# A change to a kernel

A Trainium2 kernel in raw Bass. Each change is traced through the code before it is run; then its result is given, and at the end why.

## The inputs

From the reference program:

~~~python
kernel_name = 'mk_adj_ffn_d1_adj_256_9159a9'
~~~

The reference program's inputs, by name, type and shape:

~~~text
x: float32 [8, 2048, 256]
adj: int32 [2048, 2048]
L0_gnn_W: float32 [256, 256]
L0_gnn_a: float32 [512, 1]
L0_ffn_router_w1: float32 [256, 128]
L0_ffn_router_b1: float32 [128]
L0_ffn_router_w2: float32 [128, 6]
L0_ffn_router_b2: float32 [6]
L0_ffn_expert_w1: float32 [6, 256, 256]
L0_ffn_expert_b1: float32 [6, 256]
L0_ffn_expert_w2: float32 [6, 256, 256]
L0_ffn_expert_b2: float32 [6, 256]
L0_ffn_expert_w3: float32 [6, 256, 256]
L0_ffn_expert_b3: float32 [6, 256]
~~~

## The kernel

This version passes the check below. Parts that the changes do not touch are left out, as marked.

~~~python
from contextlib import ExitStack
import numpy as np
import concourse.bass as bass
from concourse import mybir
ALU = mybir.AluOpType
ACT = mybir.ActivationFunctionType
AX = mybir.AxisListType
RMAX = bass.bass_isa.ReduceOp.max
F32 = mybir.dt.float32
F32R = mybir.dt.float32r
BF16 = mybir.dt.bfloat16
U8 = mybir.dt.uint8
I32 = mybir.dt.int32
U32 = mybir.dt.uint32
P = 128
BATCH, NODES, FEAT = 8, 2048, 256
TOKENS = BATCH * NODES
KF = FEAT // P
TILES = TOKENS // P
BT = NODES // P
GT = 2
GROUPS = TILES // GT
BG = BT // GT
GW = GT * P
EXPERTS, LAYERS, RH = 6, 3, 128
# ... lines 26 to 36 stand in the diff
OUT_ROWS = TOKENS + CHUNK
CH = 4
NC = BT // CH
SLOTS = 2 * BT - CH
AHEAD = BG - 1
CENTER = 60.0
SLOPE = 0.2
EPS = 1e-5
SW = 2 * FEAT + 2
def at_least(eng, sem, value):
    if not (isinstance(value, int) and value <= 0):
        eng.wait_ge(sem, value)
def waits_apart(eng, passed, *waits):
    for sem, v in waits:
        at_least(eng, sem, v)
    eng.sem_inc(passed, 1)
def project_stage(nc, t, A):
    with ExitStack() as ctx:
        def sb(name, shape, dt):
            return ctx.enter_context(nc.sbuf_tensor(name, shape, dt))
        def sem(name):
            return ctx.enter_context(nc.semaphore(name))
# ... lines 59 to 77 left out
        raw = sb("adj_raw", [P, 2, NODES], I32)
# ... lines 79 to 90 left out
        ps_T = ctx.enter_context(nc.psum_tensor("ps_T", [P, 2, KF, GW], F32))
        ps_h = ctx.enter_context(nc.psum_tensor("ps_h", [P, 2, GT, 512], F32))
        ps_deg = ctx.enter_context(nc.psum_tensor("ps_deg", [P, BT, 2], F32))
        ps_misc = ctx.enter_context(nc.psum_tensor("ps_misc", [P, 512], F32))
# ... lines 95 to 101 left out
        whi_ready = sem("whi_ready")
        wlo_ready = sem("wlo_ready")
# ... lines 104 to 111 left out
        xhi_ready = sem("xhi_ready")
        xlo_ready = sem("xlo_ready")
# ... lines 114 to 138 left out
        def _(sp):
# ... lines 140 to 142 left out
            def batch(b):
                for u in range(BG):
# ... lines 145 to 147 left out
                    if u % 4 == 0:
                        k = b * 2 + u // 4
                        at_least(sp, adj_halves, (k - 1) * 2)
                        sp.dma_start(raw[:, u // 4, :], A["adjT"][k]).then_inc(adj_in[u // 4], 16)
# ... lines 152 to 158 left out
        def _(pool):
            pool.memset(t.ident[:, :], 0.0).then_inc(ident_zero, 1)
# ... lines 161 to 165 left out
            def batch(b):
                for s in range(2):
                    k = b * 2 + s
                    waits_apart(pool, adj_passed, (adj_in[s], (b + 1) * 16), (deg_counted, k - 1))
                    pool.tensor_scalar(adj_bf[:, s, :], raw[:, s, :], 0.0, None, ALU.is_gt).then_inc(adj_halves, 1)
# ... lines 171 to 176 left out
        def _(pe):
            def transposes(n, s):
                at_least(pe, xlo_ready, n - 1)
                pe.wait_ge(xn_ready, (n + 1) * GT)
                for k in range(KF):
                    for u in range(GT):
                        last = pe.transpose(ps_T[:, s, k, u * P:(u + 1) * P], xn[:, s, u, k * P:(k + 1) * P],
                                            t.ident[:, :])
                last.then_inc(transposed, 1)
            def project(n, s):
                at_least(pe, scores_copied, n - 1)
                pe.wait_ge(xlo_ready, n + 1)
                for u in range(GT):
                    for i, (l, r) in enumerate([(xT_hi, w_hi), (xT_hi, w_lo), (xT_lo, w_hi)]):
                        for k in range(KF):
                            last = pe.matmul(ps_h[:, s, u, 0:FEAT + 2], l[:, s, k, u * P:(u + 1) * P], r[:, k, :],
                                             start=(i == 0 and k == 0), stop=(i == 2 and k == KF - 1))
                last.then_inc(h_ready, 1)
            def count(b, s):
                k = b * 2 + s
                pe.wait_ge(adj_halves, 2 * k + 1)
                for i in range(BT):
                    last = pe.matmul(ps_deg[:, i, :], adj_bf[:, s, i * P:(i + 1) * P], ones[:, :],
                                     start=(isinstance(b, int) and s == 0 and i == 0), stop=True,
                                     skip_group_check=True)
                last.then_inc(deg_counted, 1)
# ... lines 203 to 212 left out
            pe.wait_ge(wlo_ready, 1)
# ... lines 214 to 216 left out
            for k in range(KF):
                last = pe.matmul(ps_misc[0:BATCH, 0:FEAT], bsum[:, k, :], w[:, k, 0:FEAT],
                                 start=(k == 0), stop=(k == KF - 1))
            last.then_inc(hsum_ready, 1)
            pe.wait_ge(s1_ready, 1)
            pe.wait_ge(hmean_ready, 1)
            pe.transpose(ps_misc[:, 0:TILES], s1[:, :], t.ident[:, :]).then_inc(s1T_ready, 1)
        @block.scalar
        def _(act):
            act.wait_ge(consts, 2)
            def rows(n, s):
                act.wait_ge(meanvar_ready, (n + 1) * GT)
                act.activation(std[:, s, :], meanvar[:, s, :, 1], ACT.Sqrt, bias=eps[:, 0:1]).then_inc(std_ready, 1)
            def split(n, s):
                act.wait_ge(transposed, n + 1)
                at_least(act, h_ready, n - 1)
                for k in range(KF):
                    last = act.activation(xT_hi[:, s, k, :], ps_T[:, s, k, :], ACT.Copy,
                                          accum_out=xsum[:, n, k:k + 1])
                last.then_inc(xhi_ready, 1)
            def save(n, s, n2):
                act.wait_ge(h_ready, n + 1)
                at_least(act, h_saved[s], n2 * 16)
                act.activation(hsb[:, s, :, :], ps_h[:, s, :, 0:FEAT], ACT.Copy).then_inc(h_copied, 1)
# ... lines 241 to 257 left out
            act.activation(t.col_neg[:, :], rel[:, :], ACT.Exp, scale=SLOPE).then_inc(exps_ready, 1)
# ... lines 259 to 265 left out
        def _(dve):
            dve.wait_ge(weights_in, 32)
            for s in range(2):
                for k in range(KF):
                    last = dve.tensor_tensor_reduce(junk[:, s, k, :], w[:, k, 0:FEAT], arow[:, s, :], 1.0, 0.0, ALU.mult,
# ... lines 271 to 276 left out
            def moments(n, s, n2):
# ... lines 278 to 280 left out
                waits_apart(dve, stats_passed, (stats_ready, (n + 1) * GT))
                for u in range(GT):
                    dve.bn_aggr(meanvar[:, s, u, :], stats[:, s, u, :]).then_inc(meanvar_ready, 1)
            def normalise(n, s):
# ... lines 285 to 288 left out
                for u in range(GT):
                    dve.tensor_scalar(xn[:, s, u, :], xin[:, s, u, :], meanvar[:, s, u, 0:1], rstd[:, s, u:u + 1],
                                      ALU.subtract, ALU.mult).then_inc(xn_ready, 1)
            def split(n, s):
                dve.wait_ge(xhi_ready, n + 1)
                at_least(dve, h_ready, n - 1)
                dve.tensor_tensor(xT_lo[:, s, :, :], ps_T[:, s, :, :], xT_hi[:, s, :, :].bitcast(F32), ALU.subtract
                                  ).then_inc(xlo_ready, 1)
# ... lines 297 to 308 left out
            dve.wait_ge(xhi_ready, GROUPS)
# ... lines 310 to 315 left out
            dve.tensor_scalar(t.neg_s2[:, :], s2, -1.0, None, ALU.mult).then_inc(tail, 1)
            dve.wait_ge(deg_counted, BT)
            dve.tensor_scalar(t.alone[:, :], ps_deg[:, :, 0], 0.0, None, ALU.is_equal).then_inc(tail, 1)
            dve.wait_ge(hsum_ready, 1)
            dve.tensor_scalar(hmean[:, :], ps_misc[0:BATCH, 0:FEAT], 1.0 / NODES, None, ALU.mult).then_inc(hmean_ready, 1)
# ... lines 321 to 326 left out
            dve.tensor_tensor(of_batch(rel), s2.rearrange("p (b t) -> p b t", b=BATCH), peak, ALU.subtract).then_inc(tail, 1)
            dve.tensor_tensor(of_batch(q), score[:, :, 0].rearrange("p (b t) -> p b t", b=BATCH), peak, ALU.add).then_inc(tail, 1)
            dve.wait_ge(tail, 4)
            dve.tensor_scalar(relc[:, :], rel[:, :], CENTER, None, ALU.add).then_inc(exp_in, 1)
            dve.tensor_scalar(qs[:, :], q[:, :], SLOPE, None, ALU.mult).then_inc(tail, 1)
            dve.tensor_scalar(qc[:, :], q[:, :], -CENTER, None, ALU.add).then_inc(tail, 1)
# ... lines 333 to 335 left out
            dve.tensor_tensor(qs[:, :], qs[:, :], top[:, :], ALU.subtract).then_inc(tail, 1)
            dve.wait_ge(tail, 8)
            dve.tensor_tensor(qc[:, :], qc[:, :], top[:, :], ALU.subtract).then_inc(exp_in, 1)
# ... lines 339 to 342 left out
            for i, col in enumerate((t.col_pos, t.col_neg)):
                dve.tensor_tensor(t.col_parts[:, :, i, 1], col[:, :], t.col_parts[:, :, i, 0].bitcast(F32),
                                  ALU.subtract).then_inc(tail, 1)
def attend_stage(nc, t, A):
    with ExitStack() as ctx:
        def sb(name, shape, dt):
            return ctx.enter_context(nc.sbuf_tensor(name, shape, dt))
        def sem(name):
            return ctx.enter_context(nc.semaphore(name))
        def psum(name, shape):
            return ctx.enter_context(nc.psum_tensor(name, shape, F32))
# ... lines 354 to 358 left out
        hin = sb("hin", [P, GT, FEAT], F32)
# ... lines 360 to 452 left out
        zero_saved = sem("zero_saved")
# ... lines 454 to 457 left out
        def pipeline(eng, body, start=0):
# ... lines 459 to 472 left out
        def half(n, s):
            return (n - s) // 2 if isinstance(n, int) else (n - s) // 2
        @block.sync
        def _(sp):
# ... lines 477 to 481 left out
            def load_h(m):
                at_least(sp, lo_ready, m * 2 * GT)
                sp.dma_start(hin[:, :, :], A["h"][m]).then_inc(h_in, 16)
            load_h(0)
            with sp.Fori(1, AHEAD) as m:
                load_h(m)
            def body(n, s, ahead):
                if runs(n):
                    at_least(sp, mp_ready, (n - 1) * BT)
                    sp.dma_start(s1row[:, s, :], A["s1_rows"][n].to_broadcast([P, GW])).then_inc(s1_in[s], 16)
                    if not isinstance(n, int) or n >= 2:
# ... lines 493 to 500 left out
                if runs(n):
                    if not isinstance(n, int) or n >= 2:
                        sp.wait_ge(x1_saved[s], half(n, s) * 16)
                        sp.wait_ge(xn_ready, (n - 1) * GT)
                    sp.dma_start(xres[:, s, :, :], A["x"][n]).then_inc(xr_in[s], 16)
            pipeline(sp, body)
            for s in range(2):
                sp.wait_ge(x1_saved[s], GROUPS // 2 * 16)
# ... lines 509 to 517 stand in the diff
            pool.memset(ones[:, :], 1.0).then_inc(const_zero, 1)
            pool.memset(logits[:, :, :], -3.0e38).then_inc(const_zero, 1)
            pool.iota(iota_e[:, :], [[1, EXPERTS]], base=0, channel_multiplier=0,
                      allow_small_or_imprecise_dtypes=True).then_inc(const_zero, 1)
            pool.iota(rank[:, 1, 1, 1, :], [[STRIDE, EXPERTS]], base=0, channel_multiplier=0,
                      allow_small_or_imprecise_dtypes=True).then_inc(const_zero, 1)
            pool.iota(xrow[:, 1, :, C_TOKEN], [[P, GT]], base=-GW, channel_multiplier=1,
# ... lines 525 to 528 left out
            def body(n, s, ahead):
                if runs(n):
                    for c in range(NC):
                        r = slice(c * CH, (c + 1) * CH)
                        pool.wait_ge(adj_ready, n * NC + c + 1)
                        pool.wait_ge(mp_ready, n * BT + (c + 1) * CH)
                        pool.tensor_tensor(mask_neg[:, r, :], mask_neg[:, r, :].bitcast(F32),
                                           mask_pos[:, r, :].bitcast(F32), ALU.subtract).then_inc(mm_ready, 1)
                if runs(n, 3):
                    m = n - 3
                    o = 1 - s
                    waits_apart(pool, pos_passed, (pos_ready, m + 1))
                    for u in range(GT):
                        for k in range(TOPK):
                            pool.indirect_dma_start(
                                A["lists"], bass.IndirectOffsetOnAxis(ap=pos[:, o, u, k:k + 1].bitcast(U32), axis=0),
                                xrow[:, o, u, :], None, bounds_check=LIST_ROWS - 1).then_inc(scattered[o], 16)
            pipeline(pool, body)
            for s in range(2):
                pool.wait_ge(scattered[s], GROUPS // 2 * 16 * GT * TOPK)
        @block.tensor
        def _(pe):
            def attend(n, c):
# ... lines 552 to 558 left out
                for u in range(GT):
                    if c == 0:
                        at_least(pe, att_ready, (n - 1) * GT + u + 1)
                    for j in range(c * CH, (c + 1) * CH):
                        slot = (n // BG * BT + c * CH) % SLOTS + j % CH
                        for i, (mask, acc) in enumerate(((mask_pos, u_pos[u]), (mask_neg, u_neg[u]))):
                            st = mask[:, j, u * P:(u + 1) * P]
                            pe.matmul(acc[:, 0:FEAT + 2], st, scaled[:, slot, i, 0:FEAT + 2], start=(j == 0), stop=False,
                                      skip_group_check=True)
                            last = pe.matmul(acc[:, 0:FEAT], st, scaled[:, slot, i, FEAT + 2:SW], start=False,
                                             stop=(j == BT - 1), skip_group_check=True)
                    if u == 1:
                        last.then_inc(masks_used, 1)
                    if u == 0 and c == NC - 1:
                        last.then_inc(u_ready, 1)
            def turn_rows(m, s):
                pe.wait_ge(xn_ready, (m + 1) * GT)
                at_least(pe, xT_copied, m)
                for k in range(KF):
                    for u in range(GT):
                        last = pe.transpose(ps_xT[:, k, u * P:(u + 1) * P], xrow[:, s, u, k * P:(k + 1) * P],
                                            t.ident[:, :])
                last.then_inc(xT_ready, 1)
            def router_hidden(m):
                pe.wait_ge(xT_copied, m + 1)
                at_least(pe, rh_copied, m)
                for k in range(KF):
                    last = pe.matmul(ps_rh[:, 0:GW], wr1[:, k, :], xT[:, k, :], start=(k == 0), stop=(k == KF - 1))
                last.then_inc(rh_ready, 1)
            def router_logits(m):
                pe.wait_ge(rh_copied, m + 1)
                at_least(pe, route, (m - 1) * STEPS + R_LOGITS)
                for u in range(GT):
                    last = pe.matmul(lg[:, u, 0:EXPERTS], rh[:, u * P:(u + 1) * P], wr2[:, :], start=(u == 0),
                                     stop=True, skip_group_check=True)
                last.then_inc(logits_ready, 1)
            def count_ranks(m):
                pe.wait_ge(sel_ready, m + 1)
                for i, w in enumerate((tri, ones)):
                    last = pe.matmul(ps_rk[:, i * GT * EXPERTS:(i + 1) * GT * EXPERTS], w[:, :],
                                     sel[:, :, :], start=(i == 0), stop=True, skip_group_check=True)
                last.then_inc(rank_ready, 1)
# ... lines 601 to 620 left out
        def _(act):
            act.wait_ge(const_zero, 6)
            act.wait_ge(small_in, 64)
            def scale(m):
                act.wait_ge(h_in, (m + 1) * 16)
                for u in range(GT):
                    slot = (m * GT + u) % SLOTS
                    for i, col in enumerate((t.col_pos, t.col_neg)):
                        act.activation(scaled[:, slot, i, 0:FEAT], hin[:, u, :], ACT.Copy,
                                       scale=col[:, bass.ds(m * GT + u, 1)]).then_inc(hi_ready, 1)
                act.activation(scaled[:, bass.ds(m * GT % SLOTS, GT), :, FEAT:FEAT + 2],
                               t.col_parts[:, bass.ds(m * GT, GT), :, :].bitcast(F32), ACT.Copy).then_inc(parts_ready, 1)
# ... lines 633 to 639 left out
            def body(n, s, ahead):
# ... lines 641 to 646 left out
                if runs(n, 1):
                    m = n - 1
                    for u in range(GT):
# ... lines 650 to 654 left out
                        act.activation(att[:, u, :], u_pos[u][:, 0:FEAT + 2], ACT.Copy,
                                       scale=t.row_pos[:, bass.ds(m * GT + u, 1)]).then_inc(v_ready, 1)
# ... lines 657 to 659 left out
                if runs(n, 2):
                    act.wait_ge(xT_ready, n - 2 + 1)
                    act.activation(xT[:, :, :], ps_xT[:, :, :], ACT.Copy).then_inc(xT_copied, 1)
# ... lines 663 to 675 left out
                if runs(n, 2):
                    act.wait_ge(rh_ready, n - 2 + 1)
                    act.activation(rh[:, :], ps_rh[:, 0:GW], ACT.Relu, bias=br1[:, 0:1]).then_inc(rh_copied, 1)
# ... lines 679 to 681 left out
                if runs(n, 1):
                    act.wait_ge(meanvar_ready, (m + 1) * GT)
                    act.activation(std[:, :], meanvar[:, :, 1], ACT.Sqrt, bias=eps[:, 0:1]).then_inc(std_ready, 1)
            pipeline(act, body)
        @block.vector
        def _(dve):
            def scale(m):
# ... lines 689 to 698 left out
            def masks_of(n, s):
                def mask(j):
                    if not runs(n):
                        return
                    if j == 0:
                        dve.wait_ge(s1_in[s], (half(n, s) + 1) * 16)
# ... lines 705 to 711 left out
            def take_out(m, s, u):
                dve.wait_ge(v_ready, m * GT + u + 1)
                dve.scalar_tensor_tensor(att[:, u, :], u_neg[u][:, 0:FEAT + 2], t.row_neg[:, bass.ds(m * GT + u, 1)],
                                         att[:, u, :], ALU.mult, ALU.add).then_inc(att_ready, 1)
            def finish_a(m, s, mask):
                tile = (m % BG) * GT
                dve.wait_ge(att_ready, (m + 1) * GT)
                dve.tensor_tensor(den[:, :], att[:, :, FEAT], att[:, :, FEAT + 1], ALU.add).then_inc(den_ready, 1)
                dve.wait_ge(hm_in[s], (half(m, s) + 1) * 16)
                for u in range(GT):
                    dve.scalar_tensor_tensor(att[:, u, 0:FEAT], hmean[:, s, :], t.alone[:, bass.ds(tile + u, 1)],
                                             att[:, u, 0:FEAT], ALU.mult, ALU.add).then_inc(mean_added, 1)
                dve.wait_ge(den_ready, m + 1)
                dve.tensor_tensor(den1[:, :], den[:, :], t.alone[:, bass.ds(tile, GT)], ALU.add).then_inc(den1_ready, 1)
# ... lines 726 to 733 left out
            def residual(m, s):
                dve.wait_ge(elu_ready, m + 1)
                dve.wait_ge(xr_in[s], (half(m, s) + 1) * 16)
                dve.scalar_tensor_tensor(xres[:, s, :, :], expo[:, :, :], -1.0, xres[:, s, :, :], ALU.add, ALU.add
                                         ).then_inc(x1_ready, 1)
            def moments(m, s):
# ... lines 740 to 742 left out
                waits_apart(dve, stats_passed, (stats_ready, (m + 1) * GT))
                for u in range(GT):
                    dve.bn_aggr(meanvar[:, u, :], stats[:, u, :]).then_inc(meanvar_ready, 1)
            def normalise(m, s, mask):
# ... lines 747 to 751 left out
                for u in range(GT):
                    dve.tensor_scalar(xrow[:, s, u, 0:FEAT], xres[:, s, u, :], meanvar[:, u, 0:1], rstd[:, u:u + 1],
                                      ALU.subtract, ALU.mult).then_inc(xn_ready, 1)
# ... lines 755 to 758 left out
            def choose(m, s, mask):
# ... lines 760 to 765 left out
                waits_apart(dve, route_passed, (route, m * STEPS + R_LOGITS))
# ... lines 767 to 769 left out
                waits_apart(dve, route_passed, (route, m * STEPS + R_BEST1))
# ... lines 771 to 786 left out
                dve.tensor_tensor(sel[:, :, :], chosen[:, :, 0, :], chosen[:, :, 1, :], ALU.add).then_inc(sel_ready, 1)
# ... lines 788 to 874 left out
            dve.memset(hin[:, :, :], 0.0).then_inc(zero_ready, 1)
            dve.wait_ge(route, GROUPS * STEPS)
            dve.tensor_copy(t.ends[:, :], rank[:, 1, 1, 1, :]).then_inc(counts_ready, 1)
def pad_stage(nc, t):
    with ExitStack() as ctx:
# ... lines 880 to 883 left out
        def _(pool):
            pool.memset(t.pad[:, :, :], 0.0).then_inc(pad_zero, 1)
            pool.wait_ge(pad_zero, 1)
            pool.iota(t.pad[:, :, C_TOKEN], [[1, CU]], base=TOKENS, channel_multiplier=CU,
                      allow_small_or_imprecise_dtypes=True).then_inc(pad_ready, 1)
            pool.wait_ge(pad_ready, 1)
def expert_stage(nc, t, A):
    with ExitStack() as ctx:
        def sb(name, shape, dt):
            return ctx.enter_context(nc.sbuf_tensor(name, shape, dt))
        def sem(name):
            return ctx.enter_context(nc.semaphore(name))
        def psum(name, shape):
            return ctx.enter_context(nc.psum_tensor(name, shape, F32))
# ... lines 898 to 917 stand in the diff
        counts = sb("counts", [P, EXPERTS], F32)
        more = sb("more", [P, EXPERTS, TOKENS // CHUNK], F32)
        chunks = sb("chunks", [P, EXPERTS], F32)
        upto = sb("upto", [P, EXPERTS], F32)
        passed = sb("passed", [P, CHUNKS, EXPERTS], F32)
        passed_n = sb("passed_n", [P, CHUNKS, EXPERTS], F32)
        owner = sb("owner", [P, CHUNKS], F32)
        before = sb("before", [P, CHUNKS], F32)
        offset = sb("offset", [P, CHUNKS], F32)
        base = sb("base", [P, CHUNKS], F32)
        owner5 = sb("owner5", [P, CHUNKS], F32)
# ... lines 929 to 940 stand in the diff
        plan_ready = sem("plan_ready")
        pads_saved = sem("pads_saved")
        rows_in = [sem(f"rows_in{i}") for i in range(2)]
        cur_ready = sem("cur_ready")
        bias_ready = sem("bias_ready")
        x_turned = sem("x_turned")
        xhi_ready = sem("xhi3_ready")
        xlo_ready = sem("xlo3_ready")
        z_ready = sem("z_ready")
        relu_ready = sem("relu_ready")
        ahi_ready = sem("ahi_ready")
        alo_ready = sem("alo_ready")
        first_ready = sem("first_ready")
        weight_ready = sem("weight_ready")
        token_ready = sem("token_ready")
        out_ready = sem("out_ready")
# ... lines 957 to 988 stand in the diff
                sp.dma_start(A["lists"][bass.ds(end, CHUNK), :].rearrange("(p u) f -> p u f", p=P), t.pad[:, :, :]
# ... lines 990 to 1002 stand in the diff
            pool.iota(iota_m[:, :], [[CHUNK, TOKENS // CHUNK]], base=0, channel_multiplier=0,
                      allow_small_or_imprecise_dtypes=True).then_inc(consts, 1)
            pool.iota(iota_c[:, :], [[1, CHUNKS]], base=0, channel_multiplier=0,
                      allow_small_or_imprecise_dtypes=True).then_inc(consts, 1)
# ... lines 1007 to 1095 stand in the diff
            def next_step(v, ins):
                ins.then_inc(plan, 1)
                dve.wait_ge(plan, v)
            dve.wait_ge(consts, 3)
            next_step(1, dve.tensor_tensor(counts[:, :], t.ends[:, :], starts[:, :], ALU.subtract))
            next_step(2, dve.tensor_tensor(
                more[:, :, :], counts[:, :].unsqueeze(2).to_broadcast([P, EXPERTS, TOKENS // CHUNK]),
                iota_m[:, :].unsqueeze(1).to_broadcast([P, EXPERTS, TOKENS // CHUNK]), ALU.is_gt))
            next_step(3, dve.tensor_reduce(chunks[:, :], more[:, :, :], AX.X, ALU.add))
            next_step(4, dve.tensor_copy(upto[:, 0:1], chunks[:, 0:1]))
            for e in range(1, EXPERTS):
                next_step(4 + e, dve.tensor_tensor(upto[:, e:e + 1], upto[:, e - 1:e], chunks[:, e:e + 1], ALU.add))
            wide = [P, CHUNKS, EXPERTS]
            next_step(10, dve.tensor_tensor(passed[:, :, :], iota_c[:, :].unsqueeze(2).to_broadcast(wide),
                                            upto[:, :].unsqueeze(1).to_broadcast(wide), ALU.is_ge))
            next_step(11, dve.tensor_tensor(passed_n[:, :, :], passed[:, :, :],
                                            chunks[:, :].unsqueeze(1).to_broadcast(wide), ALU.mult))
            next_step(12, dve.tensor_reduce(owner[:, :], passed[:, :, :], AX.X, ALU.add))
            next_step(13, dve.tensor_reduce(before[:, :], passed_n[:, :, :], AX.X, ALU.add))
            next_step(14, dve.tensor_tensor(offset[:, :], iota_c[:, :], before[:, :], ALU.subtract))
            next_step(15, dve.tensor_scalar(offset[:, :], offset[:, :], float(CHUNK), None, ALU.mult))
            next_step(16, dve.scalar_tensor_tensor(base[:, :], owner[:, :], float(STRIDE), offset[:, :], ALU.mult, ALU.add))
            next_step(17, dve.tensor_scalar(base[:, :], base[:, :], float(IDLE), None, ALU.min))
            next_step(18, dve.tensor_scalar(owner5[:, :], owner[:, :], float(EXPERTS - 1), None, ALU.min))
            next_step(19, dve.tensor_copy(base_i[:, :], base[:, :]))
            next_step(20, dve.tensor_copy(ends_i[:, :], t.ends[:, :]))
# ... lines 1122 to 1172 stand in the diff
def build(nc, A):
    with ExitStack() as ctx:
        def sb(name, shape, dt):
            return ctx.enter_context(nc.sbuf_tensor(name, shape, dt))
        k = Kept()
        k.ident = sb("ident", [P, P], F32)
        k.ends = sb("ends", [P, EXPERTS], F32)
# ... lines 1180 to 1192 left out
        k.pad = sb("pad", [P, CU, ROW], F32)
        pad_stage(nc, k)
        expert_stage(nc, k, A)
_INS = [("x", (TOKENS, FEAT), F32), ("adjT", (NODES, NODES), I32), ("L0_gnn_W", (FEAT, FEAT), F32),
# ... lines 1197 to 1200 left out
def kernel(**inputs):
# ... lines 1202 to 1208 left out
        args[name] = nc.dram_tensor(name, shape, dt, kind="ExternalInput").ap()
    out = nc.dram_tensor("out", (OUT_ROWS, FEAT), F32, kind="ExternalOutput").ap()
    tokens = "(n u p) f -> n p u f"
    A = {
        "x": args["x"].rearrange(tokens, u=GT, p=P),
        "adjT": args["adjT"].rearrange("(k p) i -> k p i", p=P),
        "W": args["L0_gnn_W"], "a": args["L0_gnn_a"], "out": out,
# ... lines 1216 to 1223 stand in the diff
        "b2": args["L0_ffn_expert_b2"], "b3": args["L0_ffn_expert_b3"],
        "lists": nc.dram_tensor("lists", (LIST_ROWS, ROW), F32, kind="Internal").ap(),
        "h": nc.dram_tensor("h", (GROUPS, P, GT, FEAT), F32, kind="Internal").ap(),
    }
    s1 = nc.dram_tensor("s1_rows", (TOKENS,), F32, kind="Internal").ap()
    A["s1_save"] = s1.rearrange("(t p) -> t p", p=P)
    A["s1_rows"] = s1.rearrange("(n one i) -> n one i", one=1, i=GW)
# ... lines 1231 to 1233 left out
    return r.results[0]["out"][:TOKENS].reshape(BATCH, NODES, FEAT)
~~~

## The check

Each version is built for the chip and then run in the instruction-level simulator with its race detector on. The run must end, and the outputs must be finite and agree with the reference within bounds. A version can fail by a data race, a semaphore race, a deadlock, NaN or inf, wrong values, a read of memory that it has not written, or a refusal by the build. The simulator fills memory that was never written with NaN and refuses most reads of bytes that still belong to an earlier tile.

## Change 1, to the kernel above

~~~diff
--- before.py
+++ after.py
@@ -26,11 +26,11 @@
 TOPK = 2
 ROW = FEAT + 4
 C_W2, C_DW, C_TOKEN, C_FIRST = range(FEAT, ROW)
-CHUNK = 1024
+CHUNK = 512
 CU = CHUNK // P
-HALF = 512
-HU = HALF // P
-CHUNKS = TOPK * TOKENS // CHUNK + EXPERTS - 1
+PAIR = 2
+TURNS = -(-(TOPK * TOKENS // CHUNK + EXPERTS - 1) // PAIR)
+CHUNKS = TURNS * PAIR
 STRIDE = TOKENS + CHUNK
 IDLE = EXPERTS * STRIDE
 LIST_ROWS = IDLE + CHUNK
@@ -509,9 +509,7 @@
             sp.wait_ge(zero_ready, 1)
             sp.dma_start(A["out_pad"], hin[:, :, :]).then_inc(zero_saved, 16)
             sp.dma_start(A["out_pad2"], hin[:, :, :]).then_inc(zero_saved, 16)
-            sp.dma_start(A["out_pad3"], hin[:, :, :]).then_inc(zero_saved, 16)
-            sp.dma_start(A["out_pad4"], hin[:, :, :]).then_inc(zero_saved, 16)
-            sp.wait_ge(zero_saved, 64)
+            sp.wait_ge(zero_saved, 32)
         @block.gpsimd
         def _(pool):
             pool.memset(eps[:, :], EPS).then_inc(const_zero, 1)
@@ -898,20 +896,20 @@
         M = FEAT // P
         all_hi = sb("all_hi", [P, EXPERTS, LAYERS, KF, FEAT], F32R)
         all_lo = sb("all_lo", [P, EXPERTS, LAYERS, KF, FEAT], F32R)
-        cur_hi = sb("cur_hi", [P, 2, LAYERS, KF, FEAT], F32R)
-        cur_lo = sb("cur_lo", [P, 2, LAYERS, KF, FEAT], F32R)
+        cur_hi = sb("cur_hi", [P, 2, PAIR, 2, KF, FEAT], F32R)
+        cur_lo = sb("cur_lo", [P, 2, PAIR, 2, KF, FEAT], F32R)
         bias_all = sb("bias_all", [P, 2, EXPERTS, M], F32)
-        bias = sb("bias", [P, 2, 2, M], F32)
+        bias = sb("bias", [P, 2, PAIR, 2, M], F32)
         b3 = sb("b3", [P, EXPERTS, FEAT], F32)
-        rows = sb("rows", [P, 2, CU, ROW], F32)
-        act_hi = [sb(f"act_hi{i}", [P, KF, HALF], F32R) for i in range(4)]
-        act_lo = [sb(f"act_lo{i}", [P, KF, HALF], F32R) for i in range(4)]
-        relu = sb("relu", [P, 2, HALF], F32)
-        y = sb("y", [P, 2, CU, FEAT], F32)
-        raw = [sb(f"w_raw{i}", [P, KF, FEAT], F32) for i in range(2)]
-        first = sb("first", [P, 2, CU], F32)
-        weight = sb("weight", [P, 2, CU], F32)
-        token = sb("token", [P, 2, CU], I32)
+        rows = sb("rows", [P, 2, PAIR, CU, ROW], F32)
+        x_hi, a1_hi, a2_hi = ([sb(f"{n}_hi{h}", [P, KF, CHUNK], F32R) for h in range(PAIR)] for n in ("x", "a1", "a2"))
+        x_lo, a1_lo, a2_lo = ([sb(f"{n}_lo{h}", [P, KF, CHUNK], F32R) for h in range(PAIR)] for n in ("x", "a1", "a2"))
+        relu = sb("relu", [P, 2, CHUNK], F32)
+        y = sb("y", [P, 2, PAIR, CU, FEAT], F32)
+        RAWS = 2 * PAIR * CU // KF
+        first = sb("first", [P, 2, PAIR, CU], F32)
+        weight = sb("weight", [P, 2, PAIR, CU], F32)
+        token = sb("token", [P, 2, PAIR, CU], I32)
         iota_m = sb("iota_m", [P, TOKENS // CHUNK], F32)
         iota_c = sb("iota_c", [P, CHUNKS], F32)
         starts = sb("starts", [P, EXPERTS], F32)
@@ -929,12 +927,12 @@
         base_i = sb("base_i", [P, CHUNKS], I32)
         owner_i = sb("owner_i", [P, CHUNKS], I32)
         ends_i = sb("ends_i", [P, EXPERTS], I32)
-        ps_x = [psum(f"ps_x{k}", [P, HALF]) for k in range(KF)]
-        ps_a = [[psum(f"ps_a{h}{m}", [P, HALF]) for m in range(M)] for h in range(2)]
-        ps_y = [psum(f"ps_y{i}", [P, 512]) for i in range(2)]
+        ps_x = [psum(f"ps_x{k}", [P, CHUNK]) for k in range(KF)]
+        ps_a = [[psum(f"ps_a{h}{m}", [P, CHUNK]) for m in range(M)] for h in range(PAIR)]
+        ps_y = [psum(f"ps_y{i}", [P, 2, FEAT]) for i in range(CU // 2)]
         consts = sem("consts3")
         biases_in = sem("biases_in")
-        raw_in = [sem(f"raw_in{i}") for i in range(2)]
+        raw_in = [sem(f"raw_in{i}") for i in range(RAWS)]
         whi_ready = sem("whi3_ready")
         wlo_ready = sem("wlo3_ready")
         plan = sem("plan")
@@ -957,32 +955,40 @@
         y_scaled = sem("y_scaled")
         y_ready = sem("y_ready")
         added = sem("added")
-        out_passed = sem("out_passed")
+        add_passed = sem("add_passed")
         load_passed = sem("load_passed")
-        ZC = 2 * 2 * M
+        ZC = 2 * PAIR * M
+        TU = PAIR * CU
         block = ctx.enter_context(nc.Block())
         def turns(eng, body):
             body(0, 0)
             body(1, 1)
-            with eng.Fori(1, CHUNKS // 2) as i:
+            with eng.Fori(1, (TURNS - 1) // 2) as i:
                 body(i * 2, 0)
                 body(i * 2 + 1, 1)
-            for c in range(CHUNKS // 2 * 2, CHUNKS):
+            for c in range((TURNS - 1) // 2 * 2, TURNS):
                 body(c, c % 2)
+        def follows(c):
+            return not isinstance(c, int) or c + 1 < TURNS
         def half(c, s):
             return (c - s) // 2
+        def raw(n):
+            r = n % RAWS
+            per = CU // KF
+            return y[:, r // (PAIR * per), r // per % PAIR, r % per * KF:(r % per + 1) * KF, :]
         @block.sync
         def _(sp):
+            def load_weights(n):
+                e, l = n // LAYERS, n % LAYERS
+                at_least(sp, wlo_ready, n - RAWS + 1)
+                sp.dma_start(raw(n), A["w"][l][e].rearrange("(k p) f -> p k f", p=P)).then_inc(raw_in[n % RAWS], 16)
+            for n in range(RAWS):
+                load_weights(n)
             with nc.allow_non_contiguous_dma(reason="biases, one number for each partition"):
                 sp.dma_start(bias_all[:, 0, :, :], A["b1"].rearrange("e (m p) -> p e m", p=P)).then_inc(biases_in, 16)
                 sp.dma_start(bias_all[:, 1, :, :], A["b2"].rearrange("e (m p) -> p e m", p=P)).then_inc(biases_in, 16)
             sp.dma_start(b3[:, :, :], A["b3"].rearrange("(one e) f -> one e f", one=1).to_broadcast([P, EXPERTS, FEAT])
                          ).then_inc(biases_in, 16)
-            for n in range(EXPERTS * LAYERS):
-                e, l = n // LAYERS, n % LAYERS
-                at_least(sp, wlo_ready, n - 1)
-                sp.dma_start(raw[n % 2][:, :, :], A["w"][l][e].rearrange("(k p) f -> p k f", p=P)
-                             ).then_inc(raw_in[n % 2], 16)
             sp.wait_ge(plan_ready, 1)
             for e in range(EXPERTS):
                 end = sp.value_load(ends_i[0:1, e:e + 1], min_val=e * STRIDE, max_val=e * STRIDE + TOKENS)
@@ -990,13 +996,18 @@
                              ).then_inc(pads_saved, 16)
             sp.dma_start(A["lists"][IDLE:LIST_ROWS, :].rearrange("(p u) f -> p u f", p=P), t.pad[:, :, :]
                          ).then_inc(pads_saved, 16)
+            for n in range(RAWS, EXPERTS * LAYERS):
+                load_weights(n)
             sp.wait_ge(pads_saved, 16 * (EXPERTS + 1))
             def turn(c, s):
-                start = sp.value_load(base_i[0:1, bass.ds(c, 1)], min_val=0, max_val=IDLE)
-                waits_apart(sp, load_passed, (token_ready, c - 1))
-                waits_apart(sp, load_passed, (x_turned, (c - 1) * 2))
-                sp.dma_start(rows[:, s, :, :], A["lists"][bass.ds(start, CHUNK), :].rearrange("(p u) f -> p u f", p=P)
-                             ).then_inc(rows_in[s], 16)
+                starts_at = [sp.value_load(base_i[0:1, bass.ds(c * PAIR + h, 1)], min_val=0, max_val=IDLE)
+                             for h in range(PAIR)]
+                waits_apart(sp, load_passed, (token_ready, (c - 1) * PAIR))
+                waits_apart(sp, load_passed, (x_turned, (c - 1) * PAIR))
+                for h in range(PAIR):
+                    sp.dma_start(rows[:, s, h, :, :],
+                                 A["lists"][bass.ds(starts_at[h], CHUNK), :].rearrange("(p u) f -> p u f", p=P)
+                                 ).then_inc(rows_in[s], 16)
             turns(sp, turn)
         @block.gpsimd
         def _(pool):
@@ -1007,89 +1018,106 @@
             pool.iota(starts[:, :], [[STRIDE, EXPERTS]], base=0, channel_multiplier=0,
                       allow_small_or_imprecise_dtypes=True).then_inc(consts, 1)
             def turn(c, s):
-                waits_apart(pool, out_passed, (token_ready, c + 1))
-                for u in range(CU):
-                    waits_apart(pool, out_passed, (y_ready, c * CU + u + 1), (added, c * CU * 16))
-                    pool.indirect_dma_start(A["out"], bass.IndirectOffsetOnAxis(ap=token[:, s, u:u + 1].bitcast(U32), axis=0),
-                                            y[:, s, u, :], None, bounds_check=OUT_ROWS - 1, compute_op=ALU.add
-                                            ).then_inc(added, 16)
+                for h in range(PAIR):
+                    waits_apart(pool, add_passed, (token_ready, c * PAIR + h + 1))
+                    for u in range(CU):
+                        waits_apart(pool, add_passed, (y_ready, c * TU + h * CU + u + 1),
+                                    (added, (c * PAIR + h) * CU * 16))
+                        pool.indirect_dma_start(
+                            A["out"], bass.IndirectOffsetOnAxis(ap=token[:, s, h, u:u + 1].bitcast(U32), axis=0),
+                            y[:, s, h, u, :], None, bounds_check=OUT_ROWS - 1, compute_op=ALU.add).then_inc(added, 16)
             turns(pool, turn)
             pool.wait_ge(added, CHUNKS * CU * 16)
         @block.tensor
         def _(pe):
-            def turn_x(c, s, h):
-                at_least(pe, xlo_ready, c * 2 + h)
+            def turn_rows(c, s, h):
+                at_least(pe, xlo_ready, c * PAIR + h)
                 if h == 0:
-                    pe.wait_ge(rows_in[s], (half(c, s) + 1) * 16)
+                    pe.wait_ge(rows_in[s], (half(c, s) + 1) * 16 * PAIR)
                 for k in range(KF):
-                    for u in range(HU):
-                        last = pe.transpose(ps_x[k][:, u * P:(u + 1) * P],
-                                            rows[:, s, h * HU + u, k * P:(k + 1) * P], t.ident[:, :])
+                    for u in range(CU):
+                        last = pe.transpose(ps_x[k][:, u * P:(u + 1) * P], rows[:, s, h, u, k * P:(k + 1) * P],
+                                            t.ident[:, :])
                 last.then_inc(x_turned, 1)
-            def product(out, pairs):
-                n = len(pairs)
-                for i, (l, r) in enumerate(pairs):
-                    last = pe.matmul(out, l, r, start=(i == 0), stop=(i == n - 1))
-                return last
             def layer(c, s, l, h):
                 if l == 0:
-                    pe.wait_ge(xlo_ready, c * 2 + h + 1)
-                    if h == 0:
-                        pe.wait_ge(cur_ready, (c + 1) * 2)
+                    a_hi, a_lo = x_hi[h], x_lo[h]
+                    pe.wait_ge(xlo_ready, c * PAIR + h + 1)
+                    pe.wait_ge(cur_ready, (c * PAIR + h + 1) * 2)
                 else:
+                    a_hi, a_lo = a1_hi[h], a1_lo[h]
                     pe.wait_ge(alo_ready, c * ZC + (h + 1) * M)
-                src = h + 2 * l
                 for m in range(M):
-                    at_least(pe, relu_ready, c * ZC + (l - 1) * 2 * M + h * M + m + 1)
-                    cols = slice(m * P, (m + 1) * P)
-                    product(ps_a[h][m][:, :],
-                            [(w[:, s, l, k, cols], a[src][:, k, :]) for w, a in
-                             ((cur_hi, act_hi), (cur_lo, act_hi), (cur_hi, act_lo)) for k in range(KF)]
-                            ).then_inc(z_ready, 1)
-            def last_layer(c, s, h):
-                pe.wait_ge(alo_ready, c * ZC + 2 * M + (h + 1) * M)
-                for u in range(HU):
-                    n = h * HU + u
-                    at_least(pe, y_scaled, c * CU + n - 1)
+                    at_least(pe, ahi_ready, c * ZC + (l - 1) * PAIR * M + h * M + m + 1)
+                    products = [(w[:, s, h, l, k, m * P:(m + 1) * P], a[:, k, :]) for w, a in
+                                ((cur_hi, a_hi), (cur_lo, a_hi), (cur_hi, a_lo)) for k in range(KF)]
+                    for i, (w, a) in enumerate(products):
+                        last = pe.matmul(ps_a[h][m][:, :], w, a, start=(i == 0), stop=(i == len(products) - 1))
+                    last.then_inc(z_ready, 1)
+            def last_layer(c, s, h, e):
+                pe.wait_ge(alo_ready, c * ZC + (PAIR + h + 1) * M)
+                for u in range(CU):
+                    n = c * TU + h * CU + u
+                    if u % 2 == 0:
+                        at_least(pe, y_scaled, n - CU + 2)
                     tok = slice(u * P, (u + 1) * P)
-                    product(ps_y[n % 2][:, 0:FEAT],
-                            [(a[h][:, k, tok], w[:, s, 2, k, :]) for a, w in
-                             ((act_hi, cur_hi), (act_hi, cur_lo), (act_lo, cur_hi)) for k in range(KF)]
-                            ).then_inc(out_ready, 1)
+                    products = [(a[h][:, k, tok], w[:, bass.ds(e, 1), 2, k, :].squeeze(1)) for a, w in
+                                ((a2_hi, all_hi), (a2_hi, all_lo), (a2_lo, all_hi)) for k in range(KF)]
+                    for i, (a, w) in enumerate(products):
+                        last = pe.matmul(ps_y[u // 2][:, u % 2, :], a, w, start=(i == 0 and u % 2 == 0),
+                                         stop=(i == len(products) - 1), skip_group_check=True)
+                    last.then_inc(out_ready, 1)
             def turn(c, s):
-                turn_x(c, s, 0)
-                turn_x(c, s, 1)
+                experts = [pe.value_load(owner_i[0:1, bass.ds(c * PAIR + h, 1)], min_val=0, max_val=EXPERTS - 1)
+                           for h in range(PAIR)]
                 for l in range(2):
-                    for h in range(2):
+                    for h in range(PAIR):
                         layer(c, s, l, h)
-                for h in range(2):
-                    last_layer(c, s, h)
+                for h in range(PAIR):
+                    if follows(c):
+                        turn_rows(c + 1, 1 - s, h)
+                    last_layer(c, s, h, experts[h])
+            pe.wait_ge(plan_ready, 1)
+            for h in range(PAIR):
+                turn_rows(0, 0, h)
             turns(pe, turn)
         @block.scalar
         def _(act):
-            act.wait_ge(biases_in, 48)
+            for n in range(EXPERTS * LAYERS):
+                e, l = n // LAYERS, n % LAYERS
+                act.wait_ge(raw_in[n % RAWS], (n // RAWS + 1) * 16)
+                act.activation(all_hi[:, e, l, :, :], raw(n), ACT.Copy).then_inc(whi_ready, 1)
+            def split_rows(c, h):
+                act.wait_ge(x_turned, c * PAIR + h + 1)
+                for k in range(KF):
+                    last = act.activation(x_hi[h][:, k, :], ps_x[k][:, :], ACT.Copy)
+                last.then_inc(xhi_ready, 1)
             def turn(c, s):
-                for h in range(2):
-                    act.wait_ge(x_turned, c * 2 + h + 1)
-                    at_least(act, out_ready, (c - 1) * CU + (h + 1) * HU)
-                    for k in range(KF):
-                        act.activation(act_hi[h][:, k, :], ps_x[k][:, :], ACT.Copy).then_inc(xhi_ready, 1)
-                act.wait_ge(bias_ready, c + 1)
-                for l in range(2):
-                    for h in range(2):
+                act.wait_ge(bias_ready, (c + 1) * PAIR)
+                for l, a_hi in enumerate((a1_hi, a2_hi)):
+                    for h in range(PAIR):
                         for m in range(M):
-                            i = l * 2 * M + h * M + m
+                            i = (l * PAIR + h) * M + m
                             act.wait_ge(z_ready, c * ZC + i + 1)
                             at_least(act, alo_ready, c * ZC + i - 1)
-                            act.activation(relu[:, m, :], ps_a[h][m][:, :], ACT.Relu, bias=bias[:, s, l, m:m + 1]
-                                           ).then_inc(relu_ready, 1)
-                act.wait_ge(weight_ready, c + 1)
-                for n in range(CU):
-                    act.wait_ge(out_ready, c * CU + n + 1)
-                    if n == 0:
-                        at_least(act, added, (c - 1) * CU * 16)
-                    act.activation(y[:, s, n, :], ps_y[n % 2][:, 0:FEAT], ACT.Copy, scale=weight[:, s, n:n + 1]
-                                   ).then_inc(y_scaled, 1)
+                            act.activation(relu[:, i % 2, :], ps_a[h][m][:, :], ACT.Relu,
+                                           bias=bias[:, s, h, l, m:m + 1]).then_inc(relu_ready, 1)
+                            act.activation(a_hi[h][:, m, :], ps_a[h][m][:, :], ACT.Relu,
+                                           bias=bias[:, s, h, l, m:m + 1]).then_inc(ahi_ready, 1)
+                for h in range(PAIR):
+                    if follows(c):
+                        split_rows(c + 1, h)
+                    act.wait_ge(weight_ready, c * PAIR + h + 1)
+                    for u in range(CU):
+                        n = c * TU + h * CU + u
+                        act.wait_ge(out_ready, n + 1)
+                        if h == 0 and u == 0:
+                            at_least(act, added, (c - 1) * TU * 16)
+                        act.activation(y[:, s, h, u, :], ps_y[u // 2][:, u % 2, :], ACT.Copy,
+                                       scale=weight[:, s, h, u:u + 1]).then_inc(y_scaled, 1)
+            for h in range(PAIR):
+                split_rows(0, h)
+            act.wait_ge(wlo_ready, EXPERTS * LAYERS)
             turns(act, turn)
         @block.vector
         def _(dve):
@@ -1122,51 +1150,69 @@
             dve.tensor_copy(owner_i[:, :], owner5[:, :]).then_inc(plan_ready, 1)
             for n in range(EXPERTS * LAYERS):
                 e, l = n // LAYERS, n % LAYERS
-                dve.wait_ge(raw_in[n % 2], (n // 2 + 1) * 16)
-                dve.tensor_copy(all_hi[:, e, l, :, :], raw[n % 2][:, :, :]).then_inc(whi_ready, 1)
                 dve.wait_ge(whi_ready, n + 1)
-                dve.tensor_tensor(all_lo[:, e, l, :, :], raw[n % 2][:, :, :], all_hi[:, e, l, :, :].bitcast(F32),
-                                  ALU.subtract).then_inc(wlo_ready, 1)
+                dve.tensor_tensor(all_lo[:, e, l, :, :], raw(n), all_hi[:, e, l, :, :].bitcast(F32), ALU.subtract
+                                  ).then_inc(wlo_ready, 1)
             dve.wait_ge(wlo_ready, EXPERTS * LAYERS)
             dve.wait_ge(biases_in, 48)
             dve.wait_ge(plan_ready, 1)
+            def take_expert(c, s):
+                experts = [dve.value_load(owner_i[0:1, bass.ds(c * PAIR + h, 1)], min_val=0, max_val=EXPERTS - 1)
+                           for h in range(PAIR)]
+                at_least(dve, z_ready, (c - 1) * ZC)
+                for h, e in enumerate(experts):
+                    for cur, whole in ((cur_hi, all_hi), (cur_lo, all_lo)):
+                        dve.tensor_copy(cur[:, s, h, :, :, :], whole[:, bass.ds(e, 1), 0:2, :, :].squeeze(1).bitcast(F32)
+                                        ).then_inc(cur_ready, 1)
+                at_least(dve, ahi_ready, (c - 1) * ZC)
+                for h, e in enumerate(experts):
+                    dve.tensor_copy(bias[:, s, h, :, :], bias_all[:, :, bass.ds(e, 1), :].squeeze(2)).then_inc(bias_ready, 1)
+            def take_weights(c, s):
+                dve.wait_ge(rows_in[s], (half(c, s) + 1) * 16 * PAIR)
+                for h in range(PAIR):
+                    q = c * PAIR + h
+                    dve.tensor_scalar(first[:, s, h, :], rows[:, s, h, :, C_FIRST], owner5[:, bass.ds(q, 1)], None,
+                                      ALU.is_equal).then_inc(first_ready, 1)
+                dve.wait_ge(first_ready, (2 * c + 1) * PAIR)
+                dve.tensor_tensor(first[:, s, :, :], first[:, s, :, :], rows[:, s, :, :, C_DW], ALU.mult
+                                  ).then_inc(first_ready, PAIR)
+                dve.wait_ge(first_ready, (2 * c + 2) * PAIR)
+                at_least(dve, y_scaled, (c - 1) * TU)
+                dve.tensor_tensor(weight[:, s, :, :], first[:, s, :, :], rows[:, s, :, :, C_W2], ALU.add
+                                  ).then_inc(weight_ready, PAIR)
+                at_least(dve, added, (c - 1) * TU * 16)
+                dve.tensor_copy(token[:, s, :, :], rows[:, s, :, :, C_TOKEN]).then_inc(token_ready, PAIR)
+            def split_rows(c, h):
+                dve.wait_ge(xhi_ready, c * PAIR + h + 1)
+                for k in range(KF):
+                    last = dve.tensor_tensor(x_lo[h][:, k, :], ps_x[k][:, :], x_hi[h][:, k, :].bitcast(F32), ALU.subtract)
+                last.then_inc(xlo_ready, 1)
             def turn(c, s):
-                e = dve.value_load(owner_i[0:1, bass.ds(c, 1)], min_val=0, max_val=EXPERTS - 1)
-                at_least(dve, out_ready, (c - 1) * CU)
-                dve.tensor_copy(cur_hi[:, s, :, :, :], all_hi[:, bass.ds(e, 1), :, :, :].squeeze(1).bitcast(F32)).then_inc(cur_ready, 1)
-                dve.tensor_copy(cur_lo[:, s, :, :, :], all_lo[:, bass.ds(e, 1), :, :, :].squeeze(1).bitcast(F32)).then_inc(cur_ready, 1)
-                at_least(dve, relu_ready, (c - 1) * ZC)
-                dve.tensor_copy(bias[:, s, :, :], bias_all[:, :, bass.ds(e, 1), :].squeeze(2)).then_inc(bias_ready, 1)
-                for h in range(2):
-                    for k in range(KF):
-                        dve.wait_ge(xhi_ready, (c * 2 + h) * KF + k + 1)
-                        last = dve.tensor_tensor(act_lo[h][:, k, :], ps_x[k][:, :], act_hi[h][:, k, :].bitcast(F32),
-                                                 ALU.subtract)
-                    last.then_inc(xlo_ready, 1)
-                dve.wait_ge(rows_in[s], (half(c, s) + 1) * 16)
-                dve.tensor_scalar(first[:, s, :], rows[:, s, :, C_FIRST], owner5[:, bass.ds(c, 1)], None, ALU.is_equal
-                                  ).then_inc(first_ready, 1)
-                dve.wait_ge(first_ready, 2 * c + 1)
-                dve.tensor_tensor(first[:, s, :], first[:, s, :], rows[:, s, :, C_DW], ALU.mult).then_inc(first_ready, 1)
-                dve.wait_ge(first_ready, 2 * c + 2)
-                at_least(dve, y_scaled, (c - 1) * CU)
-                dve.tensor_tensor(weight[:, s, :], first[:, s, :], rows[:, s, :, C_W2], ALU.add).then_inc(weight_ready, 1)
-                at_least(dve, added, (c - 1) * CU * 16)
-                dve.tensor_copy(token[:, s, :], rows[:, s, :, C_TOKEN]).then_inc(token_ready, 1)
-                for l in range(2):
-                    for h in range(2):
+                experts = [dve.value_load(owner_i[0:1, bass.ds(c * PAIR + h, 1)], min_val=0, max_val=EXPERTS - 1)
+                           for h in range(PAIR)]
+                if follows(c):
+                    take_expert(c + 1, 1 - s)
+                for l, (a_hi, a_lo) in enumerate(((a1_hi, a1_lo), (a2_hi, a2_lo))):
+                    for h in range(PAIR):
                         for m in range(M):
-                            i = l * 2 * M + h * M + m
-                            dst = h + 2 * (1 - l)
-                            dve.wait_ge(relu_ready, c * ZC + i + 1)
-                            dve.tensor_copy(act_hi[dst][:, m, :], relu[:, m, :]).then_inc(ahi_ready, 1)
+                            i = (l * PAIR + h) * M + m
                             dve.wait_ge(ahi_ready, c * ZC + i + 1)
-                            dve.tensor_tensor(act_lo[dst][:, m, :], relu[:, m, :], act_hi[dst][:, m, :].bitcast(F32),
+                            dve.tensor_tensor(a_lo[h][:, m, :], relu[:, i % 2, :], a_hi[h][:, m, :].bitcast(F32),
                                               ALU.subtract).then_inc(alo_ready, 1)
-                for n in range(CU):
-                    dve.wait_ge(y_scaled, c * CU + n + 1)
-                    dve.scalar_tensor_tensor(y[:, s, n, :], b3[:, bass.ds(e, 1), :].squeeze(1), weight[:, s, n:n + 1],
-                                             y[:, s, n, :], ALU.mult, ALU.add).then_inc(y_ready, 1)
+                if follows(c):
+                    take_weights(c + 1, 1 - s)
+                for h in range(PAIR):
+                    if follows(c):
+                        split_rows(c + 1, h)
+                    for u in range(CU):
+                        dve.wait_ge(y_scaled, c * TU + h * CU + u + 1)
+                        dve.scalar_tensor_tensor(y[:, s, h, u, :], b3[:, bass.ds(experts[h], 1), :].squeeze(1),
+                                                 weight[:, s, h, u:u + 1], y[:, s, h, u, :], ALU.mult, ALU.add
+                                                 ).then_inc(y_ready, 1)
+            take_expert(0, 0)
+            take_weights(0, 0)
+            for h in range(PAIR):
+                split_rows(0, h)
             turns(dve, turn)
 class Kept:
     pass
@@ -1216,8 +1262,6 @@
         "x1": out[0:TOKENS, :].rearrange(tokens, u=GT, p=P),
         "out_pad": out[TOKENS:TOKENS+GW, :].rearrange("(u p) f -> p u f", u=GT),
         "out_pad2": out[TOKENS+GW:TOKENS+2*GW, :].rearrange("(u p) f -> p u f", u=GT),
-        "out_pad3": out[TOKENS+2*GW:TOKENS+3*GW, :].rearrange("(u p) f -> p u f", u=GT),
-        "out_pad4": out[TOKENS+3*GW:TOKENS+4*GW, :].rearrange("(u p) f -> p u f", u=GT),
         "router_w1": args["L0_ffn_router_w1"], "router_b1": args["L0_ffn_router_b1"],
         "router_w2": args["L0_ffn_router_w2"], "router_b2": args["L0_ffn_router_b2"],
         "w": [args[f"L0_ffn_expert_w{i}"] for i in (1, 2, 3)], "b1": args["L0_ffn_expert_b1"],
~~~

### Trace

1. Hunks in order.
- Constants: CHUNK=512, CU=4, PAIR=2, TURNS=ceil((64+5)/2)=35, CHUNKS=70.
- Attend stage: two pad stores dropped, `zero_saved` wait 32.
- Expert buffers: `cur` holds two layers per h; six activation tiles per h; `raw` tiles removed, RAWS=8 views inside `y`.
- PSUM: `ps_x` 2 banks, `ps_a` 4 banks, `ps_y` 2 tiles of [P,2,256] fp32, one 2 KiB bank each.
- ZC=8, TU=8; `turns` loops to (TURNS-1)//2=17.
- SP: weight loads through `raw(n)`, two row loads per turn.
- Pool: scatter-adds per h.
- PE: transposes moved one turn ahead; `last_layer` reads `all_hi`/`all_lo` at register `e`, two tokens tiles per `ps_y` bank.
- ACT: weight split, two Relus, `y` scaling from `ps_y`.
- DVE: `take_expert`, `take_weights`, `split_rows` prefetched.
- `A`: two pad views removed.

2. Pads. OUT_ROWS=TOKENS+512; two stores of GW=256 rows cover 512 rows, 2×16=32. Pad tokens run from TOKENS to TOKENS+127·4+3, inside the zeroed rows.

3. Loop bounds. Turns 0, 1, then Fori i=1..16 gives 2..33, then `range(34, 35)` gives 34 as an int, where `follows` is false. The last prefetch is turn 34, index 69 of 70 in `owner_i`. `added` ends at 70·4·16=4480, matching 35·8 scatters.

4. SBUF per partition, bytes: all_hi+all_lo 73728, cur 32768, rows 16640, twelve activation tiles 49152, y 16384, b3 6144, relu 4096, pad 4160, more 768, passed pair 3360: 207200. The same items before: 73728+24576+16640+32768+16384+6144+4096+8320+384+1776 plus raw 4096 = 188912. Small tiles add ident 512, six [P,70] fp32 1680 with iota_c, base_i and owner_i 560, iota_m 128, bias_all 96, bias 64, first/weight/token 192, six-wide tiles about 144: 3376, total 210576. The Trainium skill page "SBUF — State Buffer" gives about 208 KiB usable, leaving about 2,300 bytes; lines 1180 to 1192 are left out. The sum cannot be closed; a refusal for space remains possible.

5. `raw(n)` inside `y`. per=2; r=0..7 maps to s=r//4, h=r//2%2, u pair r%2: eight distinct [P,2,256] views. Load n=8 waits `wlo_ready` ≥1, which follows `whi_ready` ≥1, so both readers of raw 0 are done. ACT waits `raw_in[n%8]` at (n//8+1)·16, one DMA in flight per semaphore. ACT's first scaled write to `y` sits behind `act.wait_ge(wlo_ready, EXPERTS * LAYERS)`. Loads 8..17 come after `plan_ready`, which DVE raises before its weight loop, so no cycle forms.

6. Rows. Load for turn 2 waits `token_ready` ≥2 and `x_turned` ≥2: turn 0's readers. Both loads share `rows_in[s]` and readers wait for the full 32 per visit; the next pair on that slot is issued only after those readers.

7. `ps_x` and `x_hi`. `turn_rows(0,0,1)` waits `xlo_ready` ≥1; DVE's read follows `xhi_ready`, raised after both ACT copies, so the engines never share a bank. `split_rows(c+1,h)` overwrites `x_hi[h]` after `x_turned`, raised by transposes queued behind layer 0 of turn c; the Trainium skill page "PSUM — Partial Sum Buffer" states matmuls complete in program order.

8. `ps_a`. Turn 0, l=1, h=0, m=0 waits `ahi_ready` ≥1, raised by the second ACT read of `ps_a[0][0]`. Turn 1, l=0 waits 8−4+1=5, the read of turn 0, l=1. ACT's `alo_ready` ≥ i−1 wait frees `relu[:, i%2]`. `a2` is rewritten after `z_ready` of a later PE group; its DVE side after `ahi_ready`. Each closes.

9. `cur`, `bias`, `weight`, `token`. `take_expert(2,0)` waits `z_ready` ≥8 and `ahi_ready` ≥8, turn 0's readers of slot 0. `take_weights(2,0)` waits `y_scaled` ≥8 and `added` ≥128. Scatter group q waits `added` ≥ q·64, so accumulating groups of different experts do not overlap.

10. `ps_y` reuse. u=0 at n=4 waits `y_scaled` ≥2: ACT read n=0,1 out of bank 0. u=2 at n=6 waits ≥4: bank 1 read. At n=0 and n=2 the values −2 and 0 skip. Reuse across h is guarded.

11. `ps_y` within a bank. Does ACT read `ps_y[0][:,0,:]` while PE writes `ps_y[0][:,1,:]`? PE: u=0 group ends `last.then_inc(out_ready, 1)`, then u=1 starts with no wait, since `if u % 2 == 0` guards the only one. ACT: `act.wait_ge(out_ready, n + 1)` with n=0 passes at value 1 and reads u=0. All earlier ACT waits in turn 0 (among them `x_turned` ≥3, `weight_ready` ≥1) are met before PE reaches `last_layer`, or about then. Nothing holds ACT until `out_ready`=2, and nothing holds PE's six u=1 matmuls until `y_scaled`=1. Both touch one 2 KiB bank on all four quadrants. The Trainium skill page "PSUM — Partial Sum Buffer" states that two engines on the same bank and quadrant collide even at disjoint columns. In the passing code `ps_y[n % 2]` alternated banks with a wait before every group; that protection is gone. The same pair recurs for u=2, u=3 and in every turn.

12. Accumulation bits. `start` only at i=0, u even clears the bank; u=1's first matmul finds clear bits and overwrites; columns are disjoint. Values would be right absent the collision.

13. New operands. The moving operand `w[:, bass.ds(e, 1), 2, k, :]` uses a PE register after `pe.wait_ge(plan_ready, 1)`; the Trainium skill does not say whether the builder accepts it. PE's read of `all_*` is ordered through `cur_ready`, raised by DVE after `wlo_ready` ≥18. ACT writing float32r through Relu from PSUM is a one-input read with an SBUF output. More `value_load` registers per loop body raise a small risk at build time.

14. Deadlock run. PE turn 0: `turn_rows(1,1,0)` needs `xlo_ready` ≥2 (prologue) and rows of turn 1 (unwaited load). `turn_rows(1,1,1)` needs `xlo_ready` ≥3: DVE `split_rows(1,0)` follows `take_weights(1,1)`, whose waits are 0. DVE then needs `y_scaled` 1..4, given by `last_layer(0,0,0)`, issued earlier. The chain advances.

15. Weighing. Waits, counts and reuse close everywhere except step 11, an unordered PE write and ACT read of one PSUM bank, present on every schedule from turn 0. A build refusal for space or the register operand would come earlier but rests on unseen lines and is only possible. The forecast is a data race through the `ps_y` bank conflict.

Verdict before the run: it fails with a data race (chance of passing: 14 in 100).

### Result

The version failed with a data race.

~~~text
PsumBankConflict: PSUM bank conflict (core 0): Activation READ(ps_y0) and the earlier PE WRITE(ps_y0) both use PSUM bank 6, partitions 0-31, and nothing orders them: the earlier instruction is PE instruction #10199 and engine Activation is only synchronized with PE instructions through #10193.
Prior Instruction I-8129 :  PE Matmult out=[dt.float32@ps_y0_set+256:[[512, 128], [1, 256]]] in=[dt.float32r@all_hi_set:R[PE_tmp_8113][[9216, 128], [1, 256]], dt.float32r@a2_lo0_set+640:[[1024, 128], [1, 128]]] start_tensor_calc=False stop_tensor_calc=True tile_size=(128, 128) tile_position=(0, 0)  update:S[out_ready]++1
Current Instruction I-9123 : ACT Activation wait:S[out_ready]>=1 out=[dt.float32@y_set:[[4096, 128], [1, 256]]] in=[dt.float32@ps_y0_set:[[512, 128], [1, 256]], 0, dt.float32@weight_set:[[16, 128], [1, 1]], 0] func=ActivationFunctionType.Copy  update:S[y_scaled]++1
~~~

## Trying a fix

Step 11 found this. `#10193` ends the u=0 group; `#10199` ends the six u=1 matmuls into bank 6, while Activation waits only for `out_ready`>=1. Activation must wait for both groups of a `ps_y` tile; the PE's even-u wait already protects bank reuse.

~~~diff
--- before.py
+++ after.py
@@ -1111,5 +1111,5 @@
                     for u in range(CU):
                         n = c * TU + h * CU + u
-                        act.wait_ge(out_ready, n + 1)
+                        act.wait_ge(out_ready, n + (2 - u % 2))
                         if h == 0 and u == 0:
                             at_least(act, added, (c - 1) * TU * 16)
~~~

Even u now waits for n+2 and odd u for n+1, so both groups of a bank precede its first read. The PE needs no copy between u=0 and u=1, so no cycle forms, and the last wait is 280, which 35 turns of eight supply. No space is added. The build already got through; the remaining risk is a second fault behind this one, perhaps in the moved prefetches or the shared `rows_in` counts. Chance of passing: 86 in 100.

The patched version passed the check.

The run confirms that the wait for both groups clears the conflict, and shows no second fault behind it; the patched version was not run on a chip. It cures the fault. At odd u the new threshold equals the old one. Given up is only the overlap of the first copy with the second group's matmuls in one bank; the change otherwise stays whole.

## Why change 1 failed

The deciding rule is in the Trainium skill page "PSUM — Partial Sum Buffer": two engines on one bank and quadrant collide even at disjoint columns. Before the change `ps_y[n % 2]` alternated banks, and PE waited on `y_scaled` before reusing one.

A chip would be harmed whenever the accesses overlap: by that page, `PSUM_COLLISION`, status 1004, and mostly wrong data for the reader.

The trace in hindsight. Step 11 decided it, and the run of the patched version bears it out.

One phrase is false. Step 14 says of `take_weights(1,1)` "whose waits are 0". Only its `y_scaled` and `added` waits are 0; it also waits `rows_in[1]` ≥32 and `first_ready` ≥6 and ≥8. These are met, so the no-deadlock finding stands.

Step 4's sums (207200, 188912, 210576) recount correctly. Its doubt about space rested on left-out lines, and step 13's on what the builder accepts. Both are settled: the kernel built, and the patched version keeps the same buffers and the register operand.

To carry over. When a change packs two matmul outputs into one PSUM bank on the same quadrants, check that every read there is ordered against every matmul there, whatever columns each uses. Either the reader's wait covers the last matmul, as in the patch, or PE waits for the first read before the second group. PE's wait before it reuses the bank must cover both reads.
